# A change to a kernel

A Trainium2 kernel in raw Bass. Each change is traced through the code before it is run; then its result is given, and at the end why.

## The inputs

From the reference program:

~~~python
kernel_name = 'mk_cond_seq_d2_seqx_r4_29cc88'
~~~

The reference program's inputs, by name, type and shape:

~~~text
x: float32 [2, 1024, 288]
cond_1152: float32 [2, 288]
L0_cond_P: float32 [288, 64]
L0_cond_W: float32 [2016, 288]
L0_cond_b: float32 [2016]
L1_cond_qkv_w: float32 [288, 864]
L1_cond_qkv_b: float32 [864]
L1_cond_proj_w: float32 [288, 288]
L1_cond_proj_b: float32 [288]
L1_cond_fc1_w: float32 [288, 1152]
L1_cond_fc1_b: float32 [1152]
L1_cond_fc2_w: float32 [1152, 288]
L1_cond_fc2_b: float32 [288]
L1_cond_ada_w: float32 [288, 1728]
L1_cond_ada_b: float32 [1728]
~~~

## The kernel

This version passes the check below. Parts that the changes do not touch are left out, as marked.

~~~python
from contextlib import ExitStack
import concourse.bass as bass
from concourse import mybir
F32 = mybir.dt.float32
F16 = mybir.dt.float16
ALU = mybir.AluOpType
ACT = mybir.ActivationFunctionType
AX = mybir.AxisListType
B, T, D = 2, 1024, 288
R = 64
H, DH = 16, 18
MLP = 4 * D
P = 128
NT = B * T // P
CH = 512
NCH = B * T // CH
TPC = CH // P
BLK = ((0, 128), (128, 128), (256, 32))
NF = MLP // P
# ... lines 20 to 23 left out
FINE = 64.0
EPS = 1e-6
def build(nc, x, c, pmat, wskew, bskew, qkv_w, qkv_b, proj_w, proj_b, fc1_w, fc1_b, fc2_w, fc2_b, ada_w, ada_b, out):
    with ExitStack() as ctx:
        def sb(name, shape, dt=F32):
            return ctx.enter_context(nc.sbuf_tensor(name, shape, dt))
        def sem(name):
            return ctx.enter_context(nc.semaphore(name))
        psum = ctx.enter_context(nc.psum_tensor("psum", [P, 8, 512], F32))
        bank = [psum[:, i, :] for i in range(8)]
        X = sb("X", [P, NT, D])
        big = sb("big", [P, 22528])
        WL = big[0:WROWS, 0:WTILES * D].rearrange("p (t n) -> p t n", t=WTILES)
        o = WTILES * D
        ADA = big[:, o:o + 18 * D].rearrange("p (b n) -> p b n", b=3)
        o += 18 * D
        SWP = big[:, o:o + 3 * D].rearrange("p (b n) -> p b n", b=3)
        o += 3 * D
        SW1 = big[:, o:o + 12 * D].rearrange("p (b n) -> p b n", b=3)
        o += 12 * D
        SCB = big[0:WROWS, o:o + 6 * D].rearrange("p (s b n) -> p s b n", s=3, b=B)
        o += 6 * D
        SB2 = big[0:1, o:o + D]
        assert o + D <= 22528 - 3 * B * T
        XT = big[:, 22528 - 3 * B * T:22528].rearrange("p (b t) -> p b t", b=3)
        stage = sb("stage", [P, 18 * D])
        SWQ = stage[:, 0:9 * D].rearrange("p (b n) -> p b n", b=3)
        SW2 = stage[:, 9 * D:18 * D].rearrange("p (b n) -> p b n", b=NF)
        CB = stage[0:WROWS, 9 * D:11 * D].rearrange("p (b n) -> p b n", b=B)
        JUNK = stage[0:WROWS, 11 * D:15 * D].rearrange("p (a n) -> p a n", a=4)
        WQ = sb("WQ", [P, 5, 3 * D], F16)
        WP = sb("WP", [P, 5, D], F16)
        W1 = sb("W1", [P, 5, MLP], F16)
        W2 = sb("W2", [P, 2, NF, D], F16)
        B2 = sb("B2", [1, 2, D], F16)
        GATE = sb("GATE", [P, 2, B, D])
        MOD = sb("MOD", [P, 4, 3, B])
        ident = sb("ident", [P, P])
        ones = sb("ones", [P, P])
        scratch = sb("scratch", [P, 9320])
        used = [0]
        def part(rows, *dims):
            n = 1
            for d in dims:
                n *= d
            a = scratch[0:rows, used[0]:used[0] + n]
            used[0] += n
            if len(dims) == 2:
                a = a.rearrange("p (a b) -> p a b", a=dims[0])
            if len(dims) == 3:
                a = a.rearrange("p (a b c) -> p a b c", a=dims[0], b=dims[1])
            return a
        ZT = part(P, T)
        VR = part(WROWS, 2, B, WTILES)
        BR = part(WROWS, WTILES)
        ADAB = part(1, 6 * D)
        ROT = part(P, D)
        AD = part(P, 2, D)
        SC32 = part(P, 3, 32)
        below = part(R, R)
        lowrow = sb("lowrow", [P, 1])
        TWO = part(P, P)
        II = part(P, P)
        PS = part(P, 3, R)
        PT2 = part(P, D)
        CT = part(P, 3, B)
        SC = part(P, 3, 3, B)
        G = part(R, 2 * R)
        A = part(R, R)
        RI = part(R, R)
        SG = part(R, R)
        RHO = part(R, R)
        ROWS = part(R, 4, R)
        CG = part(R, R)
        CA = part(R, R)
        RA = part(R, R)
        DJ = part(R, 2, R)
        dg = part(R, 8)
        V2 = part(P, R)
        UP = part(R, B, R)
        NEGI = part(R, R)
        XX = part(P, 2 * R)
        YY = part(P, 2, 2 * R)
        T1 = part(P, R)
        NTs = part(P, R)
        ST = sb("ST", [P, 2, 8, NT])
        MV = sb("MV", [P, 2, NT, 2])
        BN = sb("BN", [P, 2, 6])
        FOUR = sb("FOUR", [1, P], F16)
        SELV = sb("SELV", [P, DH], F16)
# ... lines 114 to 126 stand in the diff
        assert o + 4 * CH <= 9320
        QKT = [big[:, 14336:22528].bitcast(F16).rearrange("p (w c) -> p w c", w=2),
               big[:, 0:8192].bitcast(F16).rearrange("p (w c) -> p w c", w=2)]
        VT = big[:, 8192:12288].bitcast(F16)
        E = big[:, 12288:12288 + 3 * CH].rearrange("p (a n) -> p a n", a=3)
        CST = big[:, 12288 + 3 * CH:14336].bitcast(F16)
        MASKQ, MASKK = CST[0:8, 0:CH], CST[0:9, CH:2 * CH]
        AO = stage[:, 0:NT * D].rearrange("p (b a e c d) -> p b a e c d", b=B, a=8, e=2, c=8)
        GT = [big[:, 0:NF * CH].bitcast(F16).rearrange("p (s f n) -> p s f n", s=2, f=NF),
              big[:, NF * CH:2 * NF * CH].bitcast(F16).rearrange("p (s f n) -> p s f n", s=2, f=NF)]
        G32 = big[:, 2 * NF * CH:2 * NF * CH + 2 * CH].rearrange("p (a n) -> p a n", a=2)
        YT = big[:, 2 * (NF + 1) * CH:2 * (NF + 1) * CH + 6 * D].rearrange("p (a n) -> p a n", a=6)
        vd = nc.dram_tensor("skew_entries", [B, NSKEW], F32, kind="Internal").ap()
        qkd = nc.dram_tensor("qkv_halves", [2, NCH, 3 * D, CH], F16, kind="Internal").ap()
# ... lines 141 to 149 left out
        v_sum, v_all, v_out_done, up_clear, up_in = sem("v_sum"), sem("v_all"), sem("v_out_done"), sem("up_clear"), sem("up_in")
# ... lines 151 to 155 left out
        fill_ready, fill_done = sem("fill_ready"), sem("fill_done")
# ... lines 157 to 160 left out
        delta_ready, x_rot = sem("delta_ready"), sem("x_rot")
        weights = sem("weights")
        mod_part = sem("mod_part")
        bn_s, stats, root2, scales = sem("bn_s"), sem("stats"), sem("root2"), sem("scales")
        ht_ones = sem("ht_ones")
        xn_ready, tr_ready, t32_ready, cast_done, split_done = (
            sem(n) for n in ("xn_ready", "tr_ready", "t32_ready", "cast_done", "split_done"))
        qk_ready, qk_high, qk_low = sem("qk_ready"), sem("qk_high"), sem("qk_low")
# ... lines 169 to 175 left out
        s_ready, exp_done = sem("s_ready"), sem("exp_done")
        vg_psum, vg_ready, pv_ready, o_sum, o_norm = (sem(n) for n in ("vg_psum", "vg_ready", "pv_ready", "o_sum", "o_norm"))
        proj_ready, proj_mul, x_mid = sem("proj_ready"), sem("proj_mul"), sem("x_mid")
        fc1_ready, gelu_sb, g_high, g_low = sem("fc1_ready"), sem("gelu_sb"), sem("g_high"), sem("g_low")
# ... lines 180 to 185 stand in the diff
        EXPM = bank[6]
        MISC = bank[7]
        work = ["P'", (0, 0), (0, 1), (0, 2), (2, 0), (2, 1), (2, 2), (1, 0), (0, 3), (1, 1), (1, 2), (3, 0), (3, 1), (3, 2),
                "ada 0", "ada 1", (1, 3), "mod"]
        ADA_ROWS = ((0, 1, 3, 4), (2, 5))
        FG = len(work)
        NFILL = FG + 4
        XDONE = [work.index((i + 2, 2)) + 1 for i in range(2)]
        pieces = []
        for n, w in enumerate(work):
            pieces += [(n, p_) for p_ in range({"P'": 2, "mod": 1}.get(w, 4 if w[0] == "a" else 6 if w[1] == 3 else 4))]
# ... lines 197 to 199 left out
        V_AT = 4
        V_PER = 2
        EXP_AT = 43
        NEXP = 3 + SQUARINGS
# ... lines 204 to 211 stand in the diff
        MT = [(126 * m, min(126, 3 * D - 126 * m)) for m in range(7)]
        NQ = len(MT)
        UNITS = 16 * NCH
        QSCALE = 8.0
        MROW = 16.0
        MASK = (240.0, -60000.0)
# ... lines 218 to 223 stand in the diff
            return QKT[n // 2][r:r + rows, w, 4 * u + g:4 * u + g + 64 * P - 63:64]
        block = ctx.enter_context(nc.Block())
        @block.sync
        def _(sp):
# ... lines 228 to 232 left out
            sp.dma_start(CB, c.unsqueeze(0).broadcast_to([WROWS, B, D])).then_inc(in_cb, 16)
            sp.dma_start(WL, wskew.rearrange("(p t) n -> p t n", p=WROWS)).then_inc(in_w, 16)
            for i in (0, 2, 1, 3):
                b, a = divmod(TPC * i, 8)
                sp.dma_start(X[:, TPC * i:TPC * i + TPC, :], x[b].rearrange("(p a) d -> p a d", a=8)[:, a:a + TPC, :]).then_inc(in_x[i], 16)
# ... lines 238 to 248 left out
            sp.wait_ge(v_all, 1)
# ... lines 250 to 260 left out
            def halves_out(n):
                for m, (f0, k) in enumerate(MT):
                    idx = NQ * n + m
                    sp.wait_ge(qk_low, idx + 1)
                    sp.dma_start(qkd[:, n, f0:f0 + k, :].rearrange("c f n -> f c n"), QS[0:k, idx % 4, :, :]).then_inc(qk_out[idx % 4], 16)
                for j in range(4):
                    sp.wait_ge(qk_out[j], 16 * len(range(j, NQ * (n + 1), 4)))
            def rows_in(dst, r, n, half, w, s_):
                sp.dma_start(dst[r:r + DH, :].rearrange("p (h c) -> p h c", h=H),
                             qkd[half, n, D * w:D * w + D, :].rearrange("(h d) c -> d h c", h=H)).then_inc(s_, 16)
            def qk_rows(n):
                for w, halves in ((0, (0, 1, 0)), (1, (0, 0, 1))):
                    for c_, half in enumerate(halves):
                        rows_in(QKT[n // 2][:, w, :], R * (n % 2) + DH * c_, n, half, w, qk_in[n])
            def v_rows(n):
                for half in range(2):
                    rows_in(VT, R * (n % 2) + DH * half, n, half, 2, v_in[n])
            def const_rows(n):
                r = R * (n % 2) + HALVES
                for w, k, src in ((0, 8, MASKQ), (1, 9, MASKK)):
                    sp.dma_start(QKT[n // 2][r:r + k, w, :].rearrange("p (h c) -> p h c", h=H),
                                 src.unsqueeze(1).broadcast_to([k, H, CH])).then_inc(att_rows[n // 2], 16)
# ... lines 283 to 287 left out
            sp.wait_ge(fill_done, NFILL)
# ... lines 289 to 311 left out
            for t in range(NT):
                sp.wait_ge(y_ready, t + 1)
                sp.dma_start(out[t // 8].rearrange("(p a) d -> p a d", a=8)[:, t % 8, :], YT[:, t % 6, :]).then_inc(y_out[t % 6], 16)
            for j in range(6):
                sp.wait_ge(y_out[j], 16 * len(range(j, NT, 6)))
        @block.gpsimd
        def _(pool):
            steps = [0]
            def chain(ins):
                steps[0] += 1
                ins.then_inc(pool_step, 1)
                pool.wait_ge(pool_step, steps[0])
            pool.memset(CT[:, :, :], 0.0).then_inc(ct_clear, 1)
            chain(pool.memset(ident[:, :], 0.0))
            chain(pool.memset(below[:, :], -1.0))
            chain(pool.affine_select(out=ident[:, :], in_=ident[:, :], compare_op=ALU.not_equal, fill=1.0, base=0,
                                     pattern=[[-1, P]], channel_multiplier=1))
            chain(pool.affine_select(out=below[:, :], in_=below[:, :], compare_op=ALU.is_gt, fill=0.0, base=0,
                                     pattern=[[-1, R]], channel_multiplier=1))
            chain(pool.memset(SC32[:, :, :], 0.0))
            chain(pool.memset(ones[:, :], 1.0))
            pool.tensor_copy(G[:, R:2 * R], ident[0:R, 0:R]).then_inc(consts, 1)
            pool.wait_ge(consts, 1)
            chain(pool.tensor_scalar(TWO[:, :], ident[:, :], 2.0, None, ALU.mult))
            chain(pool.tensor_scalar(NEGI[:, :], ident[0:R, 0:R], -1.0, None, ALU.mult))
            pool.memset(UP[:, :, :], 0.0).then_inc(up_clear, 1)
            for g in range(2):
                for h in range(2):
                    chain(pool.tensor_copy(II[R * g:R * g + R, R * h:R * h + R], ident[R * g:R * g + R, R * g:R * g + R]))
            pool.memset(MOD[:, :, :, :], 0.0).then_inc(consts, 1)
            pool.wait_ge(consts, 2)
            chain(pool.memset(lowrow[:, :], 0.0))
            chain(pool.memset(lowrow[64:P, :], -1.0))
            chain(pool.affine_select(out=lowrow[96:P, :], in_=lowrow[96:P, :], compare_op=ALU.not_equal, fill=0.0, base=0,
                                     pattern=[[0, 1]], channel_multiplier=1))
# ... lines 347 to 353 stand in the diff
                chain(pool.tensor_scalar(src[:, 0:2, :], src[:, 0:2, :], FINE, None, ALU.mult))
                chain(pool.tensor_copy(dst[:, 0:2, :], src[:, 0:2, :]))
                pool.tensor_tensor(dst[:, 2:4, :], src[:, 0:2, :], dst[:, 0:2, :], ALU.subtract).then_inc(weights, 1)
                r = slice(0, 98)
                chain(pool.tensor_scalar(src[r, 2, :], src[r, 2, :], FINE, None, ALU.mult))
                chain(pool.tensor_copy(dst[r, 4, :], src[r, 2, :]))
                chain(pool.tensor_scalar(dst[r, 4, :], dst[r, 4, :], lowrow[r, :], None, ALU.mult))
                pool.tensor_tensor(dst[r, 4, :], src[r, 2, :], dst[r, 4, :], ALU.add).then_inc(weights, 1)
            pool.wait_ge(in_w2, 32)
            chain(pool.tensor_scalar(SW2, SW2, FINE, None, ALU.mult))
            chain(pool.tensor_copy(W2[:, 0], SW2))
            pool.tensor_tensor(W2[:, 1], SW2, W2[:, 0], ALU.subtract).then_inc(weights, 1)
            chain(pool.tensor_scalar(SB2[:, :], SB2[:, :], FINE, None, ALU.mult))
            chain(pool.tensor_copy(B2[:, 0], SB2[:, :]))
            pool.tensor_tensor(B2[:, 1], SB2[:, :], B2[:, 0], ALU.subtract).then_inc(weights, 1)
            chain(pool.memset(MASKK, MROW))
            for dst, value, keep in ((MASKQ, MASK[0], ALU.is_equal), (MASKK[0:8], MASK[1], ALU.not_equal)):
                chain(pool.memset(dst, value))
                sel = pool.affine_select(out=dst.rearrange("p (m c) -> p m c", m=8), in_=dst.rearrange("p (m c) -> p m c", m=8),
                                         compare_op=keep, fill=0.0, base=0, pattern=[[-1, 8], [0, 64]], channel_multiplier=1)
                chain(sel) if dst is MASKQ else sel.then_inc(att_const, 1)
        @block.tensor
        def _(pe):
            pe.wait_ge(consts, 1)
            pe.wait_ge(in_p, 48)
            for b, (r0, n) in enumerate(BLK):
                mm = pe.matmul(MISC[0:R, 0:R], PS[0:n, b, :], PS[0:n, b, :], start=(b == 0), stop=(b == 2))
            mm.then_inc(gram, 1)
            def filler(n, p_):
                f = FILL[n % 2]
                if p_ == 0 and n >= 2:
                    pe.wait_ge(fill_done, n - 1)
                if work[n] == "P'":
                    for b, (r0, k) in enumerate(BLK):
                        mm = pe.matmul(f[R * p_:R * p_ + R, r0:r0 + k], PS[0:k, b, :], ident[0:k, 0:k], start=True, stop=True)
                elif work[n] == "mod":
                    pe.wait_ge(fill_done, work.index("ada 0") + 1)
                    for b, (r0, k) in enumerate(BLK):
                        mm = pe.transpose(f[0:k, P * b:P * b + P], AD[:, 0, r0:r0 + k], ident[:, :])
                elif work[n][0] == "a":
                    if p_ == 0:
# ... lines 395 to 397 left out
                    for j, v in enumerate(ADA_ROWS[int(work[n][-1])]):
                        o_, cols = f[32 * j:32 * j + 32, 0:D], slice(D * v, D * v + D)
                        if p_ < 3:
                            k = BLK[p_][1]
                            mm = pe.matmul(o_, SC32[0:k, p_, :], ADA[0:k, p_, cols], start=(p_ == 0), stop=False)
                        else:
                            mm = pe.matmul(o_, ones[0:1, 0:32], ADAB[:, cols], start=False, stop=True)
                elif work[n][1] < 3:
                    i, b = work[n]
                    if b == 0 and p_ == 0:
                        pe.wait_ge(in_x[i], 16)
                    r0, k = BLK[b]
                    mm = pe.transpose(f[0:k, P * p_:P * p_ + P], X[:, TPC * i + p_, r0:r0 + k], ident[:, :])
                else:
                    i = work[n][0]
                    if p_ == 0:
                        pe.wait_ge(fill_done, XDONE[i])
                    half, b = divmod(p_, 3)
                    r0, k = BLK[b]
                    for h in range(2):
                        c0 = CH * (i + 2 * h) + CH // 2 * half
                        mm = pe.matmul(f[R * h:R * h + R, CH // 2 * half:CH // 2 * (half + 1)], PS[0:k, b, :],
                                       XT[0:k, b, c0:c0 + CH // 2], start=(b == 0), stop=(b == 2))
                if pieces[last_piece[n]] == (n, p_):
                    mm.then_inc(fill_ready, 1)
            def gate(n):
                f = FILL[n % 2]
                pe.wait_ge(fill_done, max(n - 1, work.index("ada 1") + 1))
                g, b = divmod(n - FG, 2)
                row = 32 * g + b
                pe.matmul(f[:, 0:D], ident[0:R, row:row + 1].broadcast_to([R, P]), AD[0:R, 1, :], start=True, stop=True).then_inc(fill_ready, 1)
            def skew_matrix():
                pe.wait_ge(consts, 2)
                pe.wait_ge(up_in, 16 * (R - 1))
                for b in range(B):
                    o_ = EXPM[R * b:R * b + R, 0:R]
                    pe.matmul(o_, ident[0:R, 0:R], UP[:, b, :], start=True, stop=False)
                    mm = pe.matmul(o_, UP[:, b, :], NEGI[:, :], start=False, stop=True)
                mm.then_inc(skew_psum, 1)
            def exp_step(n):
# ... lines 438 to 441 left out
                for h in range(2):
                    cols = slice(R * h, R * h + R)
                    for b in range(B):
                        g = slice(R * b, R * b + R)
                        lhs = (XX if n < 3 else src)[g, R - R * h:2 * R - R * h]
                        mm = pe.matmul(EXPM[g, cols], lhs, src[g, cols], start=True, stop=True)
                mm.then_inc(exp_psum, 1)
            for k in range(R + LAG):
                if k < R:
# ... lines 451 to 453 left out
                    pe.matmul(PIV[k % 2][0:R, k:R + k + 1], ident[0:R, k:k + 1].broadcast_to([R, R]), G[:, k:R + k + 1],
# ... lines 455 to 458 left out
                for n, p_ in own[:1]:
                    filler(n, p_)
                j = k - LAG
                if 0 <= j < R - 1:
                    one = ident[0:R, j:j + 1].broadcast_to([R, R])
# ... lines 464 to 470 left out
                for n, p_ in own[1:]:
                    filler(n, p_)
# ... lines 473 to 477 left out
            for b in range(B):
                g = slice(R * b, R * b + R)
                mm = pe.matmul(EXPM[g, 0:R], last[g, R:2 * R], V2[g, :], start=True, stop=True)
            mm.then_inc(rot_psum, 1)
            pe.wait_ge(rot_sb, 1)
            for b in range(B):
                g = slice(R * b, R * b + R)
                mm = pe.matmul(MISC[g, 0:R], T1[g, :], V2[g, :], start=True, stop=True)
            mm.then_inc(rot_psum, 1)
            pe.wait_ge(rot_sb, 2)
            for b in range(B):
# ... lines 489 to 504 stand in the diff
                    if 3 * n + b >= 2:
                        pe.wait_ge(t32_ready, 3 * n + b - 1)
                    f = TRB[(3 * n + b) % 2]
                    for j in range(TPC):
                        rows = 96 if b == 2 else P
                        mm = pe.transpose(f[0:rows, P * j:P * j + P], XN[:, n % 2, j, r0:r0 + rows], ident[:, :])
                    mm.then_inc(tr_ready, 1)
            def qkv(n):
                pe.wait_ge(split_done, 3 * n + 3)
                if n == 0:
# ... lines 515 to 525 stand in the diff
                    turn(n + 1)
                qkv(n)
            def maxima(s_):
                n, u = divmod(s_, 16)
# ... lines 530 to 534 left out
                for g in range(4):
                    mm = pe.matmul(MXB[s_ % 2][:, P * g:P * g + P], operand(n, 0, u, g, MROWS), operand(n, 1, u, g, MROWS),
                                   start=True, stop=True)
                mm.then_inc(mx_ready, 1)
            def scores(s_):
# ... lines 540 to 544 left out
                for g in range(4):
                    mm = pe.matmul(SB[s_ % 2][:, P * g:P * g + P], operand(n, 1, u, g, MROWS + 1), operand(n, 0, u, g, MROWS + 1),
                                   start=True, stop=True)
                mm.then_inc(s_ready, 1)
            def v_groups(w):
# ... lines 550 to 555 left out
                for g in range(16):
                    mm = pe.matmul(VB[:, DH * g:DH * g + DH], VT[r:r + 2 * DH, 16 * q + g:16 * q + g + 64 * P - 63:64], SELV[r:r + 2 * DH, :],
                                   start=True, stop=True)
                mm.then_inc(vg_psum, 1)
            def values(s_):
                w, q = divmod(s_, 4)
                pe.wait_ge(exp_done, s_ + 1)
# ... lines 563 to 576 stand in the diff
                if s_ < UNITS:
# ... lines 578 to 587 stand in the diff
                    pe.wait_ge(weights, 4)
                for j in range(TPC):
                    t = TPC * (n - NCH) + j
                    if t >= 2:
                        pe.wait_ge(proj_mul, t - 1)
                    for p_, (a_, w_, r) in enumerate(PARTS):
                        mm = pe.matmul(QB[t % 2][:, 0:D], HT[0:r, n % 2, a_, P * j:P * j + P], WP[0:r, w_, :], start=(p_ == 0), stop=(p_ == 6))
                    mm.then_inc(proj_ready, 1)
# ... lines 596 to 600 left out
            def fc1(n):
                pe.wait_ge(split_done, 3 * n + 3)
                if n == 2 * NCH:
                    pe.wait_ge(weights, 6)
                for m in range(NF):
# ... lines 606 to 608 left out
                    for p_, (a_, w_, r) in enumerate(PARTS):
                        mm = pe.matmul(FB[idx % 3], W1[0:r, w_, P * m:P * m + P], HT[0:r, n % 2, a_, :], start=(p_ == 0), stop=(p_ == 6))
                    mm.then_inc(fc1_ready, 1)
            def fc2(n):
# ... lines 613 to 617 left out
                for j in range(TPC):
                    t = TPC * c_ + j
# ... lines 620 to 624 left out
                    for f in range(NF):
                        for a_, w_ in ((0, 0), (1, 0), (0, 1)):
                            mm = pe.matmul(YB[t % 2][:, 0:D], g[:, a_, f, cols], W2[:, w_, f, :], start=False, stop=(f == NF - 1 and w_ == 1))
                    mm.then_inc(fc2_ready, 1)
# ... lines 629 to 637 left out
        def _(act):
# ... lines 639 to 644 left out
            def fill_out(n):
                act.wait_ge(fill_ready, n + 1)
                f = FILL[n % 2]
                if n >= FG:
                    g, b = divmod(n - FG, 2)
                    cp = act.mul(GATE[:, g, b, :], f[:, 0:D], 1.0 / (FINE * FINE))
                elif work[n] == "P'":
                    cp = act.copy(PT2[:, :], f[:, 0:D])
                elif work[n] == "mod":
                    act.wait_ge(consts, 2)
                    fv = f[:, 0:3 * P].rearrange("p (m v b) -> p v m b", m=3, v=4)[:, :, :, 0:B]
                    for q in range(2):
                        cp = act.activation(MOD[:, q:4:2, 0:2, :], fv[:, q:4:2, 0:2, :], ACT.Copy, scale=FINE, bias=FINE * q)
                        for rep in range(3):
                            cp = act.activation(MOD[32 * rep:32 * rep + 32, q:4:2, 2, :], fv[0:32, q:4:2, 2, :], ACT.Copy, scale=FINE, bias=FINE * q)
                            if rep < 2 or q == 0:
                                cp.then_inc(mod_part, 1)
                elif work[n][0] == "a":
                    g = int(work[n][-1])
                    rows = 32 * len(ADA_ROWS[g])
                    cp = act.copy(AD[0:rows, g, :], f[0:rows, 0:D])
                else:
                    i, b = work[n]
                    if b < 3:
                        k = BLK[b][1]
                        cp = act.copy(XT[0:k, b, CH * i:CH * i + CH], f[0:k, :])
                    else:
                        cp = act.copy(ZT[:, CH * i:CH * i + CH], f[:, :])
                cp.then_inc(fill_done, 1)
            for k in range(R + LAG + 1):
                if k < R - 1:
                    act.wait_ge(piv_inv, k + 1)
                    act.activation(RHO[:, k:k + 1], RI[:, k:k + 1], ACT.Sqrt, scale=1.0).then_inc(rho_ready, 1)
                    act.wait_ge(rho_ready, k + 1)
# ... lines 679 to 682 left out
                for n, i in last_piece.items():
                    if FIRST + i // PER == k - 1:
                        fill_out(n)
                if k == EXP_AT:
                    act.wait_ge(skew_psum, 1)
                    for h in range(2):
# ... lines 689 to 699 stand in the diff
                    act.wait_ge(tr_ready, idx + 1)
                    if idx >= 2:
                        act.wait_ge(split_done, idx - 1)
                    rows = 96 if b == 2 else P
                    batch = (n % NCH) // 2
                    src, dst = TRB[idx % 2][0:rows, :], T32[0:rows, idx % 2, :]
                    if l == 0:
                        src = src.rearrange("p (a m v) -> p a m v", a=TPC, m=8)
                        dst = dst.rearrange("p (m a v) -> p a m v", a=TPC, m=8)
                    if l is None:
                        cp = act.mul(dst, src, FINE)
# ... lines 711 to 713 left out
                    cp.then_inc(t32_ready, 1)
            def qkv_out(n):
                for m, (f0, k) in enumerate(MT):
                    idx = NQ * n + m
# ... lines 718 to 730 stand in the diff
                    act.wait_ge(pv_ready, s_ - 2)
# ... lines 732 to 750 stand in the diff
                    act.wait_ge(fc1_ready, idx + 1)
                    if idx >= 2:
                        act.wait_ge(g_low, idx - 1)
                    act.activation(G32[:, idx % 2, :], FB[idx % 3], ACT.Gelu, scale=1.0 / (FINE * FINE)).then_inc(gelu_sb, 1)
# ... lines 755 to 760 left out
        def _(dve):
# ... lines 762 to 767 left out
            def silu_cond():
                dve.wait_ge(silu_e, 1)
                dve.tensor_scalar(SC[:, 1], SC[:, 0], 1.0, None, ALU.add).then_inc(silu_e, 1)
# ... lines 771 to 773 left out
                dve.tensor_tensor(SC32[:, :, 0:B], SC[:, 2], CT[:, :, :], ALU.mult).then_inc(silu, 1)
# ... lines 775 to 779 left out
            def skew_entries(t):
# ... lines 781 to 783 left out
                for b in range(B):
                    n = B * t + b
                    if n >= 4:
                        dve.wait_ge(v_sum, n - 3)
                    dve.tensor_tensor_reduce(JUNK[:, n % 4, :], WL[:, t, :], SCB[:, 2, b, :], 1.0, 0.0, ALU.mult, ALU.add,
# ... lines 789 to 792 left out
            def exp_out(n):
                dst = YY[:, (n + 1) % 2, :]
                if n == -1:
                    dve.wait_ge(skew_ready, 2)
                    op = dve.scalar_tensor_tensor(out=dst, in0=XX[:, :], scalar=0.25, in1=II[:, :], op0=ALU.mult, op1=ALU.add)
                else:
                    dve.wait_ge(exp_psum, n + 1)
                    if n < 2:
                        op = dve.scalar_tensor_tensor(out=dst, in0=EXPM[:, 0:2 * R], scalar=1.0 / (3 - n), in1=II[:, :], op0=ALU.mult, op1=ALU.add)
                    elif n == 2:
                        op = dve.tensor_copy(dst, EXPM[:, 0:2 * R])
                    else:
                        dve.wait_ge(exp_sb, n + 1)
                        op = dve.scalar_tensor_tensor(out=dst, in0=YY[:, n % 2, :], scalar=2.0, in1=EXPM[:, 0:2 * R], op0=ALU.mult, op1=ALU.add)
# ... lines 807 to 809 left out
            for k in range(R + LAG):
# ... lines 811 to 814 left out
                if k < R - 1:
# ... lines 816 to 818 left out
                    dve.scalar_tensor_tensor(out=G[:, k + 1:R + k + 1], in0=PIV[k % 2][0:R, k + 1:R + k + 1], scalar=CG[:, k:k + 1],
                                             in1=G[:, k + 1:R + k + 1], op0=ALU.mult, op1=ALU.add).then_inc(g_new, 1)
                if 0 <= j < R - 1:
# ... lines 822 to 826 left out
                    dve.scalar_tensor_tensor(out=A[:, j + 1:R], in0=AROW[j % 2][0:R, j + 1:R], scalar=CA[:, j:j + 1],
                                             in1=A[:, j + 1:R], op0=ALU.mult, op1=ALU.add).then_inc(a_new, 1)
# ... lines 829 to 835 left out
                if k == V_AT + WTILES:
                    dve.wait_ge(v_sum, B * WTILES)
                    dve.wait_ge(in_br, 16)
                    dve.tensor_tensor(VR[:, 1], VR[:, 0], BR.unsqueeze(1).broadcast_to([WROWS, B, WTILES]), ALU.add).then_inc(v_all, 1)
# ... lines 840 to 843 left out
            for n, src in ((0, RI), (1, SG)):
                dve.tensor_tensor_reduce(DJ[:, n, :], src[:, :], ident[0:R, 0:R], 1.0, 0.0, ALU.mult, ALU.add, dg[:, n:n + 1]).then_inc(diag, 1)
# ... lines 846 to 849 left out
            dve.tensor_scalar(dg[:, 4:5], dg[:, 3:4], dg[:, 0:1], dg[:, 2:3], ALU.mult, ALU.add).then_inc(root, 1)
# ... lines 851 to 860 left out
            dve.tensor_copy(ROT[:, :], PIV[0][:, 0:D]).then_inc(rot_sb, 1)
            def stat(l, t):
                idx = NT * l + t
                if t >= 2 or l:
                    dve.wait_ge(bn_s, 2 * idx - 2)
# ... lines 866 to 888 stand in the diff
                for j in range(TPC):
                    t = TPC * (n % NCH) + j
                    if l is None:
                        dve.tensor_copy(XN[:, n % 2, j, 0:D], stage[:, D * t:D * t + D]).then_inc(xn_main, 1)
                    else:
                        dve.tensor_scalar(XN[:, n % 2, j, 0:D], X[:, t, :], MV[:, l, t, 0:1], ST[:, l, 6, t:t + 1],
                                          ALU.subtract, ALU.mult).then_inc(xn_main, 1)
                dve.wait_ge(xn_main, TPC * (n + 1))
                dve.tensor_copy(XN[:, n % 2, :, D:DX].rearrange("p t (a c) -> p t a c", a=2),
                                XN[:, n % 2, :, D - 32:D].unsqueeze(2).broadcast_to([P, TPC, 2, 32])).then_inc(xn_ready, 1)
            def split(n):
                for b in range(3):
                    idx = 3 * n + b
                    dve.wait_ge(t32_ready, idx + 1)
                    if b == 0 and n >= 2:
                        if n < NCH:
                            dve.wait_ge(qk_ready, NQ * (n - 1))
                        elif NCH + 2 <= n < 2 * NCH:
                            dve.wait_ge(proj_ready, TPC * (n - NCH - 1))
                        elif n >= 2 * NCH + 2:
                            dve.wait_ge(fc1_ready, NF * (n - 2 * NCH - 1))
                        elif n >= 2 * NCH:
                            dve.wait_ge(proj_ready, TPC * (n - NCH - 1))
                    rows = slice(0, 96) if b == 2 else slice(0, P)
                    high = HT[rows, n % 2, 4 if b == 2 else b, :]
# ... lines 914 to 916 left out
                    low = HT[rows, n % 2, 4 if b == 2 else 2 + b, :]
                    high = HT[rows, n % 2, 4 if b == 2 else b, :]
                    dve.tensor_tensor(low, T32[rows, idx % 2, :], high, ALU.subtract).then_inc(split_done, 1)
            def ones_rows(n):
# ... lines 921 to 936 stand in the diff
            split(0)
            for n in range(NCH):
                if n + 1 < NCH:
                    split(n + 1)
# ... lines 941 to 950 stand in the diff
                dve.tensor_reduce(MX[:, n, 4 * u:4 * u + 4], MXB[s_ % 2].rearrange("p (g c) -> p g c", g=4), AX.X, ALU.max,
                                  negate=True).then_inc(mx_used, 1)
                if u == 15:
                    dve.wait_ge(mx_used, s_ + 1)
# ... lines 955 to 978 stand in the diff
            split(NCH)
            for n in range(NCH, 2 * NCH):
                if n + 1 < 2 * NCH:
                    split(n + 1)
                for j in range(TPC):
                    t = TPC * (n - NCH) + j
# ... lines 985 to 987 left out
                    dve.tensor_tensor(YT[:, t % 6, :], QB[t % 2][:, 0:D], GATE[:, 0, t // 8, :], ALU.mult).then_inc(proj_mul, 1)
                    dve.wait_ge(proj_mul, t + 1)
                    dve.tensor_tensor(X[:, t, :], X[:, t, :], YT[:, t % 6, :], ALU.add).then_inc(x_mid, 1)
                    dve.wait_ge(x_mid, t + 1)
# ... lines 992 to 998 stand in the diff
            def gelu_split(n):
                c_ = n - 2 * NCH
                for m in range(NF):
                    idx = NF * c_ + m
                    dve.wait_ge(gelu_sb, idx + 1)
                    if m == 0 and c_ >= 2:
                        dve.wait_ge(fc2_ready, TPC * (c_ - 1))
                    dve.tensor_scalar(GT[c_ % 2][:, 0, m, :], G32[:, idx % 2, :], FINE, None, ALU.mult).then_inc(g_high, 1)
                    dve.wait_ge(g_high, idx + 1)
                    dve.scalar_tensor_tensor(out=GT[c_ % 2][:, 1, m, :], in0=G32[:, idx % 2, :], scalar=FINE,
                                             in1=GT[c_ % 2][:, 0, m, :], op0=ALU.mult, op1=ALU.subtract).then_inc(g_low, 1)
            def result(n):
                for j in range(TPC):
                    t = TPC * (n - 2 * NCH) + j
# ... lines 1013 to 1017 left out
                    dve.tensor_tensor(YT[:, t % 6, :], YT[:, t % 6, :], X[:, t, :], ALU.add).then_inc(y_ready, 1)
# ... lines 1019 to 1044 left out
~~~

## The check

Each version is built for the chip and then run in the instruction-level simulator with its race detector on. The run must end, and the outputs must be finite and agree with the reference within bounds. A version can fail by a data race, a semaphore race, a deadlock, NaN or inf, wrong values, a read of memory that it has not written, or a refusal by the build. The simulator fills memory that was never written with NaN and refuses most reads of bytes that still belong to an earlier tile.

## Change 1, to the kernel above

~~~diff
--- before.py
+++ after.py
@@ -114,13 +114,14 @@
         MX = sb("MX", [P, NCH, 64])
         MR = sb("MR", [P, NCH, 64], F16)
         RD = sb("RD", [P, 2, 16])
-        VG = sb("VG", [P, 2, 16, DH + 1])
         o = 0
         DX = D + 64
         XN = scratch[:, o:o + 2 * TPC * DX].rearrange("p (a t n) -> p a t n", a=2, t=TPC)
         o += 2 * TPC * DX
         T32 = scratch[:, o:o + 2 * CH].rearrange("p (a n) -> p a n", a=2)
+        VG = scratch[:, o:o + 2 * CH].rearrange("p (a g d) -> p a g d", a=2, g=16)
         o += 2 * CH
+        OT = [scratch[:, o + a_ * 5 * CH // 2:o + a_ * 5 * CH // 2 + CH] for a_ in range(2)]
         HT = scratch[:, o:o + 5 * CH].bitcast(F16).rearrange("p (a s n) -> p a s n", a=2, s=5)
         o += 5 * CH
         QS = scratch[:, o:o + 4 * CH].bitcast(F16).rearrange("p (a s n) -> p a s n", a=4, s=2)
@@ -180,6 +181,7 @@
         fc2_ready, y_mul, y_ready = sem("fc2_ready"), sem("y_mul"), sem("y_ready")
         y_out = [sem(f"y_out{i}") for i in range(6)]
         xn_main = sem("xn_main")
+        vg_clear, ot_ready, o_turned = sem("vg_clear"), sem("ot_ready"), sem("o_turned")
         PIV = [bank[0], bank[1]]
         AROW = [bank[2], bank[5]]
         FILL = [bank[3], bank[4]]
@@ -204,8 +206,8 @@
         LAG = 2
         assert FIRST + len(pieces) // PER < R + LAG and EXP_AT + NEXP + 2 < R + LAG
         TRB = [bank[0], bank[1]]
-        QB = [bank[2], bank[3]]
-        MXB, SB, VB, PO = [bank[0], bank[1]], [bank[2], bank[3]], bank[4], [bank[5], bank[6]]
+        QB = [bank[2], bank[5], bank[6]]
+        MXB, SB, VB, PO, OB = [bank[0], bank[1]], [bank[2], bank[3]], bank[4], [bank[5], bank[6]], bank[7]
         FB = [bank[2], bank[3], bank[4]]
         YB = [bank[5], bank[6]]
         PARTS = ((0, 0, P), (1, 1, P), (2, 0, P), (3, 1, P), (0, 2, P), (1, 3, P), (4, 4, 98))
@@ -218,6 +220,7 @@
         HALVES = 3 * DH
         MROWS = HALVES + 8
         LEAD = 22
+        NORMS = [(0, TPC * n, TPC) for n in range(NCH)] + [(1, 8 * b, 8) for b in range(B)]
         BEHIND = 2
         def operand(n, w, u, g, rows):
             r = R * (n % 2)
@@ -347,7 +350,6 @@
             chain(pool.tensor_copy(SELV[:, :], ident[:, 0:DH]))
             for j in (DH, R, R + DH):
                 chain(pool.tensor_tensor(SELV[:, :], SELV[:, :], ident[:, j:j + DH], ALU.add))
-            chain(pool.memset(VG[:, :, :, DH:DH + 1], 1.0))
             chain(pool.memset(FOUR[:, :], FINE))
             for src, dst, n, s_ in ((SWQ, WQ, 3 * D, in_wq), (SWP, WP, D, in_wp), (SW1, W1, MLP, in_w1)):
                 pool.wait_ge(s_, 96)
@@ -489,16 +491,19 @@
                 g = slice(R * b, R * b + R)
                 mm = pe.matmul(PIV[0][g, 0:D], NTs[g, :], PT2[g, :], start=True, stop=True)
             mm.then_inc(rot_psum, 1)
-            for n in range(FG, NFILL):
-                gate(n)
             pe.wait_ge(rot_sb, 3)
-            pe.wait_ge(fill_done, NFILL)
-            for t in range(NT):
+            pe.wait_ge(fill_done, FG)
+            def delta(t):
                 if t >= 2:
                     pe.wait_ge(x_rot, t - 1)
                 b, a = divmod(t, 8)
                 g = slice(R * b, R * b + R)
                 pe.matmul(FILL[t % 2][:, 0:D], ZT[g, P * a:P * a + P], ROT[g, :], start=True, stop=True).then_inc(delta_ready, 1)
+            for t in range(2 * TPC):
+                delta(t)
+            pe.wait_ge(x_rot, 2 * TPC)
+            for n in range(FG, NFILL):
+                gate(n)
             def turn(n):
                 pe.wait_ge(xn_ready, n + 1)
                 for b, (r0, k) in enumerate(BLK):
@@ -515,11 +520,15 @@
                     pe.wait_ge(weights, 2)
                 for m, (f0, k) in enumerate(MT):
                     idx = NQ * n + m
-                    if idx >= 2:
-                        pe.wait_ge(qk_low, idx - 1)
+                    if idx >= 3:
+                        pe.wait_ge(qk_low, idx - 2)
                     for p_, (a_, w_, r) in enumerate(PARTS):
-                        mm = pe.matmul(QB[idx % 2][0:k, :], WQ[0:r, w_, f0:f0 + k], HT[0:r, n % 2, a_, :], start=(p_ == 0), stop=(p_ == 6))
+                        mm = pe.matmul(QB[idx % 3][0:k, :], WQ[0:r, w_, f0:f0 + k], HT[0:r, n % 2, a_, :], start=(p_ == 0), stop=(p_ == 6))
                     mm.then_inc(qk_ready, 1)
+                    if m < TPC and n + 2 < NCH:
+                        if n == 0 and m == 0:
+                            pe.wait_ge(fill_done, NFILL)
+                        delta(TPC * (n + 2) + m)
             turn(0)
             for n in range(NCH):
                 if n + 1 < NCH:
@@ -563,14 +572,21 @@
                 if q == 0:
                     pe.wait_ge(vg_ready, w + 1)
                     if w >= 2:
-                        pe.wait_ge(o_norm, w - 1)
+                        pe.wait_ge(ot_ready, w - 1)
                 for g in range(4):
-                    mm = pe.matmul(PO[w % 2][:, (DH + 1) * (4 * q + g):(DH + 1) * (4 * q + g + 1)], E[:, s_ % 3, P * g:P * g + P],
-                                   VG[:, w % 2, 4 * q + g, :], start=True, stop=True)
+                    mm = pe.matmul(PO[w % 2][32 * g:32 * g + 32, P * q:P * q + P], VG[:, w % 2, 4 * q + g, :],
+                                   E[:, s_ % 3, P * g:P * g + P], start=True, stop=True)
                 mm.then_inc(pv_ready, 1)
+            def turn_values(w):
+                pe.wait_ge(ot_ready, w + 1)
+                if w:
+                    pe.wait_ge(o_norm, w)
+                for q in range(4):
+                    mm = pe.transpose(OB[:, P * q:P * q + P], OT[w % 2][:, P * q:P * q + P], ident[:, :])
+                mm.then_inc(o_turned, 1)
             pe.wait_ge(t32_ready, 3 * NCH)
             pe.wait_ge(qk_low, NQ * NCH)
-            for s_ in range(UNITS + LEAD + BEHIND):
+            for s_ in range(UNITS + LEAD + 4):
                 st = s_ - LEAD
                 if st == -1:
                     v_groups(0)
@@ -578,10 +594,12 @@
                     maxima(s_)
                 if 0 <= st < UNITS:
                     scores(st)
-                if st >= BEHIND:
+                if 0 <= st - BEHIND < UNITS:
                     values(st - BEHIND)
                     if st % 4 == 2 and st // 4 + 1 < UNITS // 4:
                         v_groups(st // 4 + 1)
+                if st >= 7 and st % 4 == 3:
+                    turn_values(st // 4 - 1)
             def project(n):
                 pe.wait_ge(split_done, 3 * n + 3)
                 if n == NCH:
@@ -689,11 +707,10 @@
                         act.mul(XX[:, R * h:R * h + R], EXPM[:, 0:R], (1 - 2 * h) * 2.0 ** -SQUARINGS).then_inc(skew_ready, 1)
             act.wait_ge(diag, 2)
             act.activation(dg[:, 2:3], dg[:, 0:1], ACT.Sqrt, scale=1.0).then_inc(root, 1)
-            for n in range(FG, NFILL):
-                fill_out(n)
-            def norm_root(l):
-                act.wait_ge(stats, l + 1)
-                act.activation(ST[:, l, 1, :], ST[:, l, 0, :], ACT.Sqrt).then_inc(root2, 1)
+            def norm_root(q):
+                l, t0, k = NORMS[q]
+                act.wait_ge(stats, q + 1)
+                act.activation(ST[:, l, 1, t0:t0 + k], ST[:, l, 0, t0:t0 + k], ACT.Sqrt).then_inc(root2, 1)
             def turn_out(n, l):
                 for b in range(3):
                     idx = 3 * n + b
@@ -718,13 +735,18 @@
                     act.wait_ge(qk_ready, idx + 1)
                     if idx >= 4:
                         act.wait_ge(qk_out[idx % 4], 16 * (idx // 4))
-                    act.mul(QS[0:k, idx % 4, 0, :], QB[idx % 2][0:k, :], QSCALE / (FINE * FINE)).then_inc(qk_high, 1)
+                    act.mul(QS[0:k, idx % 4, 0, :], QB[idx % 3][0:k, :], QSCALE / (FINE * FINE)).then_inc(qk_high, 1)
             norm_root(0)
+            norm_root(1)
+            for n in range(FG, NFILL):
+                fill_out(n)
             turn_out(0, 0)
             for n in range(NCH):
                 if n + 1 < NCH:
                     turn_out(n + 1, 0)
                 qkv_out(n)
+                if n + 2 < NCH:
+                    norm_root(n + 2)
             def exponentials(s_):
                 act.wait_ge(s_ready, s_ + 1)
                 if s_ >= 3:
@@ -732,19 +754,30 @@
                 act.activation(E[:, s_ % 3, :], SB[s_ % 2], ACT.Exp, scale=DH ** -0.5 / (QSCALE * QSCALE)).then_inc(exp_done, 1)
             def v_out(w):
                 act.wait_ge(vg_psum, w + 1)
+                if w == 0:
+                    act.wait_ge(vg_clear, 2)
                 if w >= 2:
                     act.wait_ge(pv_ready, 4 * w - 4)
                 act.mul(VG[:, w % 2, :, 0:DH], VB[:, 0:16 * DH].rearrange("p (g d) -> p g d", g=16), 1.0 / QSCALE).then_inc(vg_ready, 1)
+            def values_out(w):
+                act.wait_ge(pv_ready, 4 * w + 4)
+                if w >= 2:
+                    act.wait_ge(o_turned, w - 1)
+                act.copy(OT[w % 2], PO[w % 2]).then_inc(ot_ready, 1)
             v_out(0)
-            for st in range(UNITS):
-                exponentials(st)
+            for st in range(UNITS + 4):
+                if st < UNITS:
+                    exponentials(st)
                 if st >= BEHIND and st % 4 == 2 and st // 4 + 1 < UNITS // 4:
                     v_out(st // 4 + 1)
+                if st >= 6 and st % 4 == 2:
+                    values_out((st - 6) // 4)
             turn_out(NCH, None)
             for n in range(NCH, 2 * NCH):
                 if n + 1 < 2 * NCH:
                     turn_out(n + 1, None)
-            norm_root(1)
+            norm_root(NCH)
+            norm_root(NCH + 1)
             def gelu(n):
                 for m in range(NF):
                     idx = NF * (n - 2 * NCH) + m
@@ -866,23 +899,23 @@
                 dve.bn_stats(BN[:, t % 2, :], X[:, t, :]).then_inc(bn_s, 1)
                 dve.wait_ge(bn_s, 2 * idx + 1)
                 dve.bn_aggr(MV[:, l, t, :], BN[:, t % 2, :]).then_inc(bn_s, 1)
-            def norm_scales(l):
-                s_ = ST[:, l]
-                n0 = 5 * l
-                dve.wait_ge(bn_s, 2 * NT * (l + 1))
-                dve.tensor_scalar(s_[:, 0, :], MV[:, l, :, 1], EPS, None, ALU.add).then_inc(stats, 1)
-                dve.wait_ge(root2, l + 1)
-                dve.wait_ge(stats, l + 1)
+            def norm_scales(q):
+                l, t0, k = NORMS[q]
+                s_ = ST[:, l, :, t0:t0 + k]
+                dve.wait_ge(bn_s, 2 * (NT * l + t0 + k))
+                dve.tensor_scalar(s_[:, 0, :], MV[:, l, t0:t0 + k, 1], EPS, None, ALU.add).then_inc(stats, 1)
+                dve.wait_ge(root2, q + 1)
+                dve.wait_ge(stats, q + 1)
                 dve.reciprocal(s_[:, 2, :], s_[:, 1, :]).then_inc(scales, 1)
-                dve.wait_ge(scales, n0 + 1)
+                dve.wait_ge(scales, 5 * q + 1)
                 dve.tensor_tensor(s_[:, 3, :], s_[:, 2, :], s_[:, 2, :], ALU.mult).then_inc(scales, 1)
-                dve.wait_ge(scales, n0 + 2)
+                dve.wait_ge(scales, 5 * q + 2)
                 dve.tensor_tensor(s_[:, 4, :], s_[:, 3, :], s_[:, 0, :], ALU.mult).then_inc(scales, 1)
-                dve.wait_ge(scales, n0 + 3)
+                dve.wait_ge(scales, 5 * q + 3)
                 dve.tensor_scalar(s_[:, 5, :], s_[:, 4, :], -0.5, 1.5, ALU.mult, ALU.add).then_inc(scales, 1)
-                dve.wait_ge(scales, n0 + 4)
+                dve.wait_ge(scales, 5 * q + 4)
                 dve.tensor_tensor(s_[:, 6, :], s_[:, 5, :], s_[:, 2, :], ALU.mult).then_inc(scales, 1)
-                dve.wait_ge(scales, n0 + 5)
+                dve.wait_ge(scales, 5 * q + 5)
             def source(n, l):
                 if n >= 2:
                     dve.wait_ge(tr_ready, 3 * n - 3)
@@ -921,16 +954,21 @@
                 for a_ in range(2):
                     dve.memset(HT[96:P, a_, 4, :], FINE).then_inc(ht_ones, 1)
                 dve.wait_ge(ht_ones, 2 * n + 2)
-            for t in range(NT):
+            def rotated(t):
                 dve.wait_ge(delta_ready, t + 1)
                 dve.tensor_tensor(X[:, t, :], FILL[t % 2][:, 0:D], X[:, t, :], ALU.add).then_inc(x_rot, 1)
                 if t >= 1:
                     dve.wait_ge(x_rot, t)
-                    stat(0, t - 1)
-            dve.wait_ge(x_rot, NT)
-            stat(0, NT - 1)
-            norm_scales(0)
-            dve.wait_ge(fill_done, NFILL)
+                    if t % TPC:
+                        stat(0, t - 1)
+                if t % TPC == TPC - 1:
+                    dve.wait_ge(x_rot, t + 1)
+                    stat(0, t)
+            for t in range(2 * TPC):
+                rotated(t)
+                if t % TPC == TPC - 1:
+                    norm_scales(t // TPC)
+            dve.wait_ge(fill_done, FG)
             ones_rows(0)
             source(0, 0)
             source(1, 0)
@@ -941,10 +979,17 @@
                 for m, (f0, k) in enumerate(MT):
                     idx = NQ * n + m
                     dve.wait_ge(qk_high, idx + 1)
-                    dve.scalar_tensor_tensor(out=QS[0:k, idx % 4, 1, :], in0=QB[idx % 2][0:k, :], scalar=QSCALE / (FINE * FINE),
+                    dve.scalar_tensor_tensor(out=QS[0:k, idx % 4, 1, :], in0=QB[idx % 3][0:k, :], scalar=QSCALE / (FINE * FINE),
                                              in1=QS[0:k, idx % 4, 0, :], op0=ALU.mult, op1=ALU.subtract).then_inc(qk_low, 1)
+                    if m < TPC and n + 2 < NCH:
+                        rotated(TPC * (n + 2) + m)
                 if n + 2 < NCH:
+                    norm_scales(n + 2)
                     source(n + 2, 0)
+            dve.wait_ge(split_done, 3 * NCH)
+            dve.memset(VG[:, :, :, :], 0.0).then_inc(vg_clear, 1)
+            dve.wait_ge(vg_clear, 1)
+            dve.memset(VG[:, :, :, DH:DH + 1], 1.0).then_inc(vg_clear, 1)
             def maximum(s_):
                 n, u = divmod(s_, 16)
                 dve.wait_ge(mx_ready, s_ + 1)
@@ -955,24 +1000,24 @@
                     dve.tensor_scalar(MR[:, n, :], MX[:, n, :], 1.0 / MROW, None, ALU.mult).then_inc(mx_half, 1)
             def normalise(w):
                 n, q = divmod(w, 4)
-                dve.wait_ge(pv_ready, 4 * w + 4)
+                dve.wait_ge(o_turned, w + 1)
                 if w == 0:
                     dve.wait_ge(weights, 8)
                 if w >= 2:
                     dve.wait_ge(o_norm, w - 1)
-                po = PO[w % 2][:, 0:16 * (DH + 1)].rearrange("p (g d) -> p g d", g=16)
+                po = OB.rearrange("p (g d) -> p g d", g=16)
                 dve.reciprocal(RD[:, w % 2, :], po[:, :, DH]).then_inc(o_sum, 1)
                 dve.wait_ge(o_sum, w + 1)
                 dve.tensor_tensor(AO[:, n // 2, :, :, 4 * (n % 2) + q, :],
                                   po[:, :, 0:DH].rearrange("p (a e) d -> p a e d", e=2),
                                   RD[:, w % 2, :].rearrange("p (a e) -> p a e", e=2).unsqueeze(3).broadcast_to([P, 8, 2, DH]),
                                   ALU.mult).then_inc(o_norm, 1)
-            for s_ in range(UNITS + LEAD + BEHIND):
+            for s_ in range(UNITS + LEAD + 5):
                 if s_ < UNITS:
                     maximum(s_)
-                k = s_ - LEAD - BEHIND - 3
-                if k >= 0 and k % 4 == 0:
-                    normalise(k // 4)
+                st = s_ - LEAD
+                if st >= 8 and st % 4 == 0:
+                    normalise(st // 4 - 2)
             dve.wait_ge(o_norm, UNITS // 4)
             source(NCH, None)
             source(NCH + 1, None)
@@ -992,7 +1037,8 @@
                     stat(1, t)
                 if n + 2 < 2 * NCH:
                     source(n + 2, None)
-            norm_scales(1)
+            norm_scales(NCH)
+            norm_scales(NCH + 1)
             source(2 * NCH, 1)
             source(2 * NCH + 1, 1)
             split(2 * NCH)
~~~

### Trace

1. The diff, hunk by hunk.
 - VG leaves its own SBUF tensor for scratch, over T32's bytes. OT[0], OT[1] are new views over HT's bytes.
 - New semaphores vg_clear, ot_ready, o_turned.
 - QB becomes banks 2, 5, 6; OB = bank 7.
 - NORMS: four entries (l=0, four tiles each), then two (l=1, eight tiles each).
 - Pool loses the memset of VG's ones column.
 - PE: delta(t) for t 0..7 precedes the gates; t 8..15 move into qkv(0), qkv(1).
 - qkv rotates three banks; values writes PO transposed; turn_values transposes OT into OB.
 - ACT: norm_root per NORMS entry, gate fill_out later, values_out added.
 - DVE: norm_scales per entry, rotated(t), two VG memsets, normalise reads OB.

2. Sizes. T32 is 2*CH = 1024 fp32 columns. VG splits 1024 into a=2, g=16, d=32, so a stationary slice VG[:, w%2, i, :] has 32 columns and gives 32 output partitions at 32g, g 0..3: legal column tiles. The matmul streams E's 128 columns; K=128. Output P*q..P*q+128, q 0..3, fills 512 columns of one bank. PO[32g+d, P*q+query-row] is thus d-major. The transpose of OT[:, P*q:+128] (128x128) gives OB[:, P*q+32g+d]; viewed "(g d)" with g=16, d=32, index 4q+g. That equals the old 4q+g group order, with DH as the sum column. Shapes agree.

3. Zeros and ones. vg_clear 1 zeros all of VG, vg_clear 2 puts 1.0 in column 18; ACT writes columns 0..17 after vg_clear >= 2 at w=0. Columns 19..31 remain 0, so OT's spare rows are finite 0. PE reads VG after vg_ready. The ones reach PE through ACT's wait on vg_clear: ordered transitively.

4. VG over T32: who still uses T32? The memset waits split_done >= 3*NCH = 12, so all DVE reads of T32 for n<4 have ended; ACT's writes precede them through t32_ready. Afterwards turn_out(NCH, None) writes T32 again on ACT, idx = 12. Its wait is split_done >= 11 and tr_ready >= 13. tr_ready 13 needs xn_ready 5, from source(NCH, None), which follows dve.wait_ge(o_norm, UNITS//4) = 16. o_norm 16 needs o_turned 16, ot_ready 16, pv_ready 64: all PE reads of VG ended. Closed.

5. OT over HT. HT spans 5*CH columns as fp32 units (2*5*512 fp16). OT[0] is the first 512 columns of half 0 (s slots 0,1), OT[1] the first 512 of half 1 at 5*CH/2 = 1280. HT slot 4, holding FINE at rows 96..127, begins at 4*512 fp16 = 1024 columns, untouched by OT. HT's last reads for QKV are PE's; values_out(0) runs after pv_ready >= 4, later in PE's queue than qkv(3), and PE waits qk_low >= 28 first. DVE reads for `low` and writes ended by split_done 12, which qkv(3) awaited. Later split(NCH) writes HT after o_norm 16, which follows o_turned 16; PE reads of OT are done. Closed.

6. PO banks 5, 6 against QB banks 5, 6. PE waits qk_low >= NQ*NCH = 28 before the attention loop, so ACT and DVE have left QB. For project, QB[t % 2] uses banks 2 and 5. Bank 5 was PO[0], read by ACT's values_out(14); PE's turn_values waits ot_ready >= 16, before project. Bank 2 is SB[0], read by exponentials; pv_ready implies exp_done. FB banks 2, 3, 4 and YB 5, 6 follow project: fc1 with its hidden waits formerly met QB banks 2 and 3. Now QB[1] is bank 5 rather than 3, so YB[0] = bank 5 is written by fc2 after project's DVE reads. fc1(2*NCH) waits split_done >= 27, which needs source(8,1), after norm_scales(5), after the bn_s of all t, after proj_mul of all. fc2 follows in PE's queue. Closed.

7. QB during qkv: banks 2, 5, 6. Earlier users: AROW = banks 2, 5 and EXPM = bank 6. rot_psum's matmuls on EXPM are read by DVE or ACT before rot_sb; PE waits rot_sb >= 3. ACT reads EXPM for XX much earlier. AROW reads end before diag, which feeds the rotation through root. Bank 6's V-step: T1 comes from rot_sb 1. Closed on the printed waits.

8. FILL banks 3, 4: delta(t) writes FILL[t%2]. PE waits fill_done >= FG=18, so ACT's pre-gate reads ended. delta(0..7), each waiting x_rot >= t-1; then PE waits x_rot >= 8, all DVE reads of FILL done; gates n=18..21 write FILL[n%2]. gate waits fill_done >= max(n-1, 16): n=18 → 17; n=19 → 18; n=20 → 19 (fill_out(18) done), same bank 18%2=0. Good. Then turn(0), turn(1), qkv(0); at m=0 PE waits fill_done >= 22, then delta(8) writes FILL[0]. ACT reads are over. delta(8) also waits x_rot >= 7. Closed.

9. Deadlock across gates. ACT order: norm_root(0), norm_root(1), fill_out(18..21), turn_out(0). norm_root(1) needs stats 2, from norm_scales(1) on DVE, after rotated(7), needing delta 7: PE issues it before the gates. DVE norm_scales(1) waits root2 >= 2. Fine. DVE then waits fill_done >= 18, source(0), source(1); PE gates need x_rot 8, held. gate(20) waits fill_done 19, from fill_out(18). Fine.

10. The qkv loop, n=0. PE: turn(1), qkv(0): m=0 matmul, fill_done 22, delta(8); m=1, delta(9); m=2, delta(10) needs x_rot 9; m=3 needs qk_low >= 1, delta(11) needs x_rot 10. DVE: split(0), split(1), then m=0: qk_high 1, qk_low 1, rotated(8). PE issues idx 1, 2 ahead without trouble. ACT: turn_out(0), turn_out(1), qkv_out(0), norm_root(2). turn_out(1) needs tr_ready from turn(1), issued before qkv(0). DVE norm_scales(2) waits root2 >= 3: ACT's norm_root(2) comes after qkv_out(0) and before turn_out(2). turn_out(2) needs source(2,0), issued after. PE turn(2) waits xn_ready 3, precedes qkv(1). No cycle. The last trip n=3 has no delta; norm_root covers q=2, 3 at n=0, 1.

11. stat with the new order. rotated(8): t%4 = 0, so no stat(7), already done in rotated(7). rotated(9) does stat(8) once x_rot >= 9; rotated(11) does stat(10), then x_rot >= 12, stat(11). For t=3: stat(2), stat(3). Order stays 0,1,2,..., with bn_s = 2t+2. norm_scales(0) waits bn_s >= 8; semaphore counts match. scales base 5q: q=4 at l=1 begins at 20, NCH+1 at 25. norm_scales(4) waits 2*(16+8)=48; norm_scales(5) 64. Its wait on bn_s is DVE's own; bn_s is already 64 by then. A wait >= 48 after later increments: all increments come in order from DVE itself, and the wait for 48 could be met only by the first 48 in order. x_rot increments likewise come from one engine.

12. x_rot wait on PE: `x_rot >= t-1` guards FILL reuse by DVE's read of t-2. Good. X tile bytes: the transposes of X for fillers ended before; fill_done 18 passes through PE and delta_ready to DVE. Good.

13. ST slicing: ST[:, l, :, t0:t0+k]; s_[:, 0, :] is [P, k]. norm_root writes ST[:, l, 1, t0..]. source reads ST[:, l, 6, t]. Source(1,0) uses tiles 4..7, scaled by q=1. source(2,0) tiles 8..11, q=2. Closed.

14. Attention pipeline. PE, st=3 → scores(3), values(1). values(3) at st=5 gives pv_ready 4. ACT values_out(0) at st=6 after exponentials(6). turn_values(0) at PE st=7, after values(5). Does exponentials(6) need anything later? scores(6) is at PE st=6, its hidden wait likely exp_done of 5. exponentials(6) writes E[0], waits pv_ready s_-2 = 4, met at st=5. v_out(2) at st=6 needs vg_psum 2... v_out(st//4+1 = 2) at st=6 waits vg_psum >= 3, from PE v_groups(2) after values(4) at st=6; and pv_ready >= 4. Fine. values_out(0) next; turn_values(0) at st=7. normalise(0) at DVE st=8, after maximum(30). DVE's maximum for s_=30 needs mx_ready 31, PE s_=30, st=8; fine, PE's maxima(30) precedes. maxima(s_) needs mx_used s_-1 presumably.

15. The back edges: turn_values(w) waits o_norm >= w. turn_values(1) at PE st=11 needs o_norm 1, DVE st=8 (s_=30). DVE's maximum(31), (32) need only PE steps before. values for w=2 at q=0 (s_=8, st=10) waits ot_ready >= 1: ACT at st=6. values_out(2) at ACT st=14 waits o_turned >= 1. All backward.

16. Last trips. PE range is UNITS+LEAD+4, st to 67: UNITS=64. values(63) at st=65; turn_values(15) at st//4-1=15, st=67. Good, and st=7 gives 0. ACT range to 67: values_out((66-6)//4=15) at st=66. DVE range +5: st to 68: normalise(68//4-2=15). Counts are 16 each. Guard `st // 4 + 1 < 16` with values in range holds; at st=66, 16+1 not < 16. But the v_groups line sits inside the values branch, st=62: 16 < 16 false. Good.

17. OB = bank 7 = MISC. Earlier uses: MISC in the Gram and rotation, PIV-phase reads ended by rot_sb. VB = bank 4 versus FILL[1] = bank 4: delta(15)'s read ended by x_rot; v_groups(0) comes after qk_low 28, whose last increments follow rotated(15) on DVE's in-order queue. qk_low is on the later DVE op; norm_scales(3) waited bn_s of stat(15), itself after x_rot 16. Closed. SB[1] = bank 3 = FILL[0], same.

18. MXB banks 0, 1 share TRB: PE waits t32_ready 12. VG memset timing: DVE's memsets precede maximum(0), and PE's v_groups(0) awaits no VG. ACT's `v_out(0)` waits vg_clear 2. Good.

19. Accumulation flags in PO: each matmul is start=True, stop=True, nothing accumulates, so the Trainium skill's zero-region clearing of bits does no harm. Row tiles are not split, since K=128; column quadrants differ. ACT reads PO[w%2] while PE writes PO[(w+1)%2], another bank. OB is written after o_norm >= w. No bank collision.

20. Remaining order: normalise's RD reuse waits o_norm >= w-1. GATE written by fill_out after consts; its read by DVE in projection follows fill_done only indirectly: DVE now waits only fill_done >= 18 instead of 22. Chain: fill_out(18..21) → PE wait fill_done 22 → delta(8) → delta_ready → rotated(8) on DVE. So GATE is ordered. AD and ROT likewise. XN over ZT: scratch's early columns hold ZT at 0..1023, and XN spans 2*4*352 = 2816 columns from 0. ZT is read by delta(8..15) inside qkv, while source(0,0) has already written XN over those bytes, unless the o offset differs; o = 0 is printed directly above XN, and `ZT = part(P, T)` is the first part.

21. Are both in the same tensor? ZT = scratch[:, 0:1024]; XN = scratch[:, 0:2816]. XN[:, 0, j] covers columns 352j..352j+351, so source(0,0) overwrites ZT columns 0..1023 wholly (j=0..2). Is that covered by waits? delta(8) reads ZT[g, P*a:...], b=1, a=0, g = rows 64..127, columns 0..127. DVE reaches source(0,0) after fill_done 18 only; PE issues delta(8) after turn(0), which waits xn_ready 1. So the write precedes the read on every schedule. ROT sits past 1024+VR and so on: VR 4*WTILES, BR, ADAB 1728, within or near 2816 too; ZT alone decides.

22. Could the printed listing reset `used` between? part takes used[0] = 0 and ZT is its first call, so ZT is at 0; no line moves it. The read of delta(8) is ordered after the write through xn_ready, so the race detector sees ordered accesses: DVE write, xn_ready, PE wait. Columns 0..127 of XN[:,0,0] are the normalised X, finite. source(2,0) writes XN[:, 0] again only after qkv(0)'s deltas 8..11 are consumed through delta_ready; source(1,0) writes columns 1408..2815 before xn_ready 2, which turn(1) awaits before qkv(0). source(3,0) after delta 12..15 likewise. So no race, but wrong multiplicands.

23. delta(8..15) then gives ROT-by-normalised-X instead of ZT. Batch 1, tiles 8..15, would take false rotation deltas: finite values, wrong. The adds into X persist through residual to out[1]. ROT's bytes start at 1024 + 4*WTILES + WTILES + 1728 = 2752 + 5*WTILES; with WTILES at least 13 it lies past 2816, and otherwise it is harmed too. Either way the forecast does not change.

24. Weighing: the waits, banks and counts of the attention rewrite close. The one fault is the moved delta(8..15), reading ZT after source(0,0) has put XN over scratch columns 0..1023. It is certain on every schedule and ordered, so it should show as finite wrong output of batch 1 rather than a race. The bytes hold written, finite data.

Verdict before the run: it gives wrong values (chance of passing: 4 in 100).

### Result

The version failed with a data race.

~~~text
RaceCondition: Single-core race (core 0)
READ(scratch) without proper synchronization with prior op WRITE(scratch) which is Activation instruction #168, but this READ is only synchronized with Activation instructions through #167.
Prior Instruction I-4437 : ACT Activation wait:S[split_done]>=3 out=[dt.float32@scratch_set+2816:[[9320, 128], [16, 4], [64, 8], [1, 16]]] in=[dt.float32@psum_set:[[4096, 128], [1, 512]], dt.float32@MOD_set+2:[[24, 128], [1, 1]], dt.float32@MOD_set+8:[[24, 128], [1, 1]], 0] func=ActivationFunctionType.Identity  update:S[t32_ready]++1
Current Instruction I-1316 :  PE Matmult wait:S[x_rot]>=7 out=[dt.float32@psum_set+1536:[[4096, 128], [1, 288]]] in=[dt.float32@scratch_set+599312:[[9320, 64], [1, 288]], dt.float32@scratch_set+596480:[[9320, 64], [1, 128]]] start_tensor_calc=True stop_tensor_calc=True tile_size=(64, 128) tile_position=(64, 0)  update:S[delta_ready]++1
~~~

## Trying a fix

The message pairs ACT's write at scratch column 2816, `T32[:, 0]` in turn_out(1) (idx 4, `split_done` >= 3), with PE's delta(8) (`x_rot` >= 7). PE's operands start at 599312 and 596480; less 64*9320, these are columns 2832 and 0: `ROT` and `ZT`. T32[0] covers 2816 to 3327, so it hits ROT (2832 to 3119). Steps 20 to 23 saw `XN` overwrite ZT but missed T32 over ROT. Moving delta(8..15) into `qkv` set off both. A wait cannot restore bytes already replaced, so both operands need storage that outlives qkv(1). QS ends at 8448. Adding 440 columns to scratch gives the needed 1312 from there and costs less than VG's released 608. The other `part` offsets stay, which keeps AD, still read by the gates, clear of XN.

~~~diff
--- before.py
+++ after.py
@@ -61,5 +61,5 @@
         ident = sb("ident", [P, P])
         ones = sb("ones", [P, P])
-        scratch = sb("scratch", [P, 9320])
+        scratch = sb("scratch", [P, 8448 + T + D])
         used = [0]
         def part(rows, *dims):
@@ -74,9 +74,11 @@
                 a = a.rearrange("p (a b c) -> p a b c", a=dims[0], b=dims[1])
             return a
-        ZT = part(P, T)
+        ZT = scratch[:, 8448:8448 + T]
+        used[0] += T
         VR = part(WROWS, 2, B, WTILES)
         BR = part(WROWS, WTILES)
         ADAB = part(1, 6 * D)
-        ROT = part(P, D)
+        ROT = scratch[:, 8448 + T:8448 + T + D]
+        used[0] += D
         AD = part(P, 2, D)
         SC32 = part(P, 3, 32)
@@ -126,5 +128,5 @@
         o += 5 * CH
         QS = scratch[:, o:o + 4 * CH].bitcast(F16).rearrange("p (a s n) -> p a s n", a=4, s=2)
-        assert o + 4 * CH <= 9320
+        assert o + 4 * CH <= 8448
         QKT = [big[:, 14336:22528].bitcast(F16).rearrange("p (w c) -> p w c", w=2),
                big[:, 0:8192].bitcast(F16).rearrange("p (w c) -> p w c", w=2)]
~~~

ZT takes columns 8448 to 9471 and ROT 9472 to 9759, beyond XN, T32, HT and QS, so the late deltas read intact operands. Every other part keeps its offset, AD included. The row grows by 1760 bytes where VG released 2432, so it should fit. The remaining risk is a second fault in the attention rewrite, which never ran to its end, or a left-out view of the scratch tail. Chance of passing: 77 in 100.

The patched version passed the check.

The run bears out that storage apart from the later buffers cures the fault; the patched version was not run on a chip. The patch adds no wait and keeps the moved deltas, giving up 1760 of the 2432 bytes that VG released. ROT could equally be an SBUF tensor of its own, with ZT still in the tail. No run tested the ZT and ROT hunks separately, and the tighter assert, a build-time guard, is not proven needed.

## Why change 1 failed

The rule comes from the code and the message: a buffer may be reused only after its last reader, and the change moved that reader later. `delta(TPC * (n + 2) + m)` inside `qkv` now reads ZT and ROT after the normalisation buffers that share scratch are in use.

A chip would be harmed. By the code, idx 0 overwrites all of ROT's rows and `source(0, 0)` overwrites ZT before `delta(8)` on every schedule (not run).

In the passing kernel all deltas preceded `turn(0)`, and `dve.wait_ge(x_rot, NT)` preceded `source`.

The trace in hindsight. Steps 21 and 22 found the right family of fault, moved deltas reading scratch after it is reused, but stopped at ZT: "ZT alone decides". Step 23 went wrong: "with WTILES at least 13 it lies past 2816, and otherwise it is harmed too". The column figures in that sentence hold, but past 2816 was treated as harmless, though `T32 = scratch[:, o:o + 2 * CH]` begins exactly there. So "Either way the forecast does not change" was false, and so was "ROT-by-normalised-X": by then T32's values had replaced ROT as well.

The printed assert `assert o + D <= 22528 - 3 * B * T` gives 40*288 + 288*WTILES <= 16384, so WTILES is at most 16. ROT therefore starts no later than 2832 and always reaches into T32. Of PE's waits before `delta(8)`, the one that reaches furthest into ACT's writes of T32 is `pe.wait_ge(t32_ready, 3 * n + b - 1)` in `turn(1)`, a count of 4 that covers idx 0 to 3. Testing idx 4 of `turn_out` against it would have shown an unordered pair, met before any output comparison.

Step 22's "So no race" covered XN only. Step 4 checked T32 only against VG, and step 20's "AD and ROT likewise" covered the writes only, not later overwriting. Step 24 then called the read of ZT "The one fault" and expected wrong output "rather than a race"; the unordered pair on ROT was a second fault and ended the run as a race. By the code, the wrong values of ZT were real in the failing version. The patched version lacks that fault too, since ZT now lies beyond XN.

To carry over. When a change moves a read later, list every buffer that later code lays over each operand's bytes, compute the columns of all operands, and check that each overlapping write that replaces an operand is held, by a chain of waits or an explicit drain, until the moved read has ended. A write ordered before the read is no race, but it still destroys the operand.
